# A change to a kernel

A Trainium2 kernel in raw Bass. Each change is traced through the code before it is run; then its result is given, and at the end why.

## The inputs

From the reference program:

~~~python
kernel_name = 'mk_seq_preln_d4_jaxref_r8_244b53'
~~~

The reference program's inputs, by name, type and shape:

~~~text
L0_attn_x: float32 [1, 2048, 128]
L0_attn_W_Q: float32 [16, 64, 128]
L0_attn_b_Q: float32 [16, 64]
L0_attn_W_K: float32 [16, 64, 128]
L0_attn_b_K: float32 [16, 64]
L0_attn_W_V: float32 [16, 64, 128]
L0_attn_b_V: float32 [16, 64]
L0_attn_W_O: float32 [16, 128, 64]
L0_attn_b_O: float32 [128]
L0_ffn_wg: float32 [128, 8]
L0_ffn_W: float32 [8, 128, 128]
L0_ffn_b: float32 [8, 128]
L1_attn_w_q: float32 [128, 1024]
L1_attn_w_k: float32 [128, 1024]
L1_attn_w_v: float32 [128, 1024]
L1_attn_w_u: float32 [1024, 128]
L1_attn_b_u: float32 [128]
L1_ffn_W_r: float32 [128, 128]
L1_ffn_W_k: float32 [128, 128]
L1_ffn_W_v: float32 [128, 128]
L1_ffn_mu_r: float32 [128]
L1_ffn_mu_k: float32 [128]
L2_attn_q_weight: float32 [128, 16, 8]
L2_attn_v_weight: float32 [128, 16, 8]
L2_attn_out_w: float32 [128, 128]
L2_attn_out_b: float32 [128]
L2_ffn_W1: float32 [512, 128]
L2_ffn_b1: float32 [512]
L2_ffn_W2: float32 [128, 512]
L2_ffn_b2: float32 [128]
L3_attn_ext_w1: float32 [5, 128, 64]
L3_attn_ext_b1: float32 [5, 64]
L3_attn_ext_w2: float32 [5, 64]
L3_attn_ext_b2: float32 [5]
L3_attn_qkv_w: float32 [128, 3072]
L3_attn_out_w: float32 [1024, 128]
L3_attn_out_b: float32 [128]
L3_attn_faw: float32 [16, 5]
L3_ffn_w1: float32 [512, 128]
L3_ffn_b1: float32 [512]
L3_ffn_w2: float32 [128, 512]
L3_ffn_b2: float32 [128]
~~~

## The kernel

This version passes the check below. Parts that the changes do not touch are left out, as marked.

~~~python
from contextlib import ExitStack
import numpy as np
import concourse.bass as bass
from concourse import mybir
F32 = mybir.dt.float32
F32R = mybir.dt.float32r
BF16 = mybir.dt.bfloat16
ALU = mybir.AluOpType
ACT = mybir.ActivationFunctionType
AX = mybir.AxisListType
P = 128
T = 2048
D = 128
NT = T // P
CH = 512
NC = T // CH
TPC = CH // P
HEADS, DH = 16, 64
PAIRS = HEADS // 2
QUADS = PAIRS // 2
E_EXP = 8
CAP = T // E_EXP
FF = 512
NJ = FF // P
EPS = 1e-5
# ... lines 26 to 31 left out
NF, FH = 5, 64
ROW_M, ROW_B, ROW_R, ROW_C = 0, 2, 4, 11
SCA, SCB, MAXB, OUT, MISC = 0, 2, 4, 6, 7
SLOT_BANK = (MISC, SCB, SCB + 1)
RING = 8
def at_least(engine, sem, value):
    if not (isinstance(value, int) and value <= 0):
        engine.wait_ge(sem, value)
def head(h2):
    return slice(h2 * DH, (h2 + 1) * DH)
class Layer:
    def __init__(self, n, causal, scale, biased, featured):
        self.n, self.causal, self.scale = n, causal, scale
        self.biased, self.featured = biased, featured
# ... lines 46 to 52 left out
        self.K = len(self.steps)
        self.G = self.K // 2
# ... lines 55 to 66 left out
        self.NS = self.sums_to[-1]
# ... lines 68 to 101 left out
        if causal:
# ... lines 103 to 107 left out
            op_at = ((4, 2), (7, 2), (10, 2), (12, 2))
        else:
# ... lines 110 to 114 left out
            op_at = ((6, 0), (10, 0), (14, 0), (18, 0))
        self.jobs = [(g - self.G, sl, kind, c) for (g, sl), (kind, c) in zip(qk_at, self.qk)]
# ... lines 117 to 125 left out
        for kind, c in self.qk[:ahead]:
# ... lines 127 to 129 left out
        while units or others or mts:
            while mts and (not units or units[0] >= self.chunk_units(mts[0])):
                self.opening.append(("job", "mt", mts.pop(0)))
            ready = not others or all(self.qk_needed(g[1]) <= 8 - sum(o[0] != "V" for o in others)
# ... lines 134 to 137 left out
                self.opening.append(("job", *others.pop(0)))
        self.n_open = len(early)
# ... lines 140 to 146 stand in the diff
        if not 0 <= x < self.G * PAIRS:
            return []
        return sorted((k % 2, n, u) for u, k in self.unit_at.items() for n in range(PAIRS)
                      if k // 2 + self.G * n == x and self.units[u][0][0] != "tile0")
    def tile0_in(self, x):
        found = [m for sl, m, u in self.units_in(x - 1) if self.featured and u == 1]
        return found[0] if found else None
# ... lines 154 to 162 stand in the diff
            if item[0] == "job":
                yield (*item, jobs % 4)
                jobs += 1
# ... lines 166 to 173 left out
    def chunk_units(self, c):
        return max(u for u, segs in enumerate(self.units) for g in segs
                   if g[0] == "seg" and g[1] // TPC == c and g[6]) + 1
    def k_needed(self, t):
        return (t // TPC if self.causal else NC - 1) + 1
# ... lines 179 to 184 stand in the diff
            return ctx.enter_context(nc.sbuf_tensor(name, shape, dt))
        def sem(name):
            return ctx.enter_context(nc.semaphore(name))
# ... lines 188 to 194 left out
        V = [sb(f"V_{p}", [P, NT, P]) for p in range(2)]
        auxQ = [sb(f"auxQ_{p}", [P, T], BF16) for p in range(2)]
        auxK = sb("auxK", [P, T], BF16)
        work = sb("work", [P, 2 * RING, CH])
        acc = sb("acc", [P, 2, 2, CH])
# ... lines 200 to 204 left out
        oT = sb("oT", [P, 2, CH])
# ... lines 206 to 209 left out
        den = rden
        wqk = [sb(f"wqk_{p}", [P, 2 * P]) for p in range(2)]
        wv = [sb(f"wv_{p}", [P, P]) for p in range(2)]
        wo = [sb(f"wo_{p}", [P, D]) for p in range(2)]
        bqk = sb("bqk", [P, 2, 2])
        bvT = sb("bvT", [P, PAIRS])
        ident = sb("ident", [P, P])
# ... lines 217 to 220 left out
        before = sb("before", [P, P])
        ones = sb("ones", [P, P])
        obias = sb("obias", [P, 6, D])
# ... lines 224 to 236 stand in the diff
        l2 = sb("l2", [P, 3, D])
        wm = sb("wm", [P, 4, FF])
        b1 = sb("b1", [P, 2, NJ])
# ... lines 240 to 247 left out
        fawT = sb("fawT", [NF, HEADS])
# ... lines 249 to 254 stand in the diff
        brow, fs = acc[0:HEADS, 0, 0, :], acc[0:NF, 0, 1, :]
        bparts = acc[0:HEADS, 1, 0, :].bitcast(BF16).rearrange("h (m q) -> h m q", m=2)
# ... lines 257 to 261 left out
        ps = ctx.enter_context(nc.psum_tensor("ps", [P, 8, CH], F32))
        def bank(b):
            return ps[:, b, :]
        def excess_of(slot):
            return over2 if slot else over
        yv = yT[:, 1:T + 1]
        const_in = sem("const_in")
        x_in = sem("x_in")
# ... lines 270 to 275 stand in the diff
        yt_psum = sem("yt_psum")
        yt_ready = sem("yt_ready")
        out_done = sem("out_done")
        A = [{k: sem(f"{k}_{L.n}") for k in (
# ... lines 280 to 317 left out
        cT_psum, cT_ready, xp_psum, xp_used, x_exp = (
            sem(s) for s in ("cT_psum", "cT_ready", "xp_psum", "xp_used", "x_exp"))
        mix_ready, r_psum, r_ready, k_psum, kr_ready, k_ready, mo_psum, mo_used = (
            sem(s) for s in ("mix_ready", "r_psum", "r_ready", "k_psum", "kr_ready", "k_ready",
                             "mo_psum", "mo_used"))
        l2_psum, l2_ready, lo_psum, lo_used = (
            sem(s) for s in ("l2_psum", "l2_ready", "lo_psum", "lo_used"))
        gam_in, gam_psum, wm_ready, wT_psum, wT_ready = (
            sem(s) for s in ("gam_in", "gam_psum", "wm_ready", "wT_psum", "wT_ready"))
        F = [{k: sem(f"{k}_{n}") for k in ("h_psum", "h_ready", "f_psum", "f_used")} for n in range(2)]
# ... lines 328 to 349 left out
        N_CONST = len(const_loads)
        @block.sync
        def _(sp):
# ... lines 353 to 429 left out
            sp.dma_start(wexp[:], a["L0_wexp"]).then_inc(const_in, 16)
            sp.wait_ge(A[0]["x_added"], NC * PAIRS)
            attention(LAYERS[1])
            sp.wait_ge(A[1]["x_added"], NC * PAIRS)
            sp.wait_ge(F[0]["f_psum"], NC)
            sp.dma_start(work[:, 8:8 + NC, :].rearrange("p c q -> p (c q)"), a["c_aux"]).then_inc(aux_in, 16)
            for c in range(NC):
                sp.wait_ge(br_ready, c + 1)
                sp.dma_start(brow_dram[:, c * CH:(c + 1) * CH], brow).then_inc(br_out, 16)
                sp.wait_ge(bp_ready, 2 * c + 2)
                sp.dma_start(bparts_dram[:, :, c * CH:(c + 1) * CH], bparts).then_inc(br_out, 16)
# ... lines 441 to 458 stand in the diff
                def mm(o, w, m, start, stop):
                    return pe.matmul(o, w, m, start=start, stop=stop, skip_group_check=True)
                def released(kind, h, c):
                    if kind in ("Q", "K"):
                        pe.wait_ge(s["lo_ready"], 8 * h + L.qk_index(kind, c) + 1)
                    elif kind == "V":
                        pe.wait_ge(s["v_ready"], NC * h + c + 1)
                    elif kind == "mt":
                        pe.wait_ge(s["mv_ready"], 2 * NC * h + 2 * c + 1)
                    elif kind == "den":
                        pe.wait_ge(s["den_ready"], NC * h + c + 1)
                    else:
                        pe.wait_ge(s["x_added"], NC * h + c + 1)
# ... lines 472 to 578 left out
                    at_least(pe, s["p_ready"], tiles - 1)
# ... lines 580 to 583 left out
                    at_least(pe, s["p_ready"], tiles)
# ... lines 585 to 593 left out
                        pe.wait_ge(s["p_ready"], tiles + 1)
# ... lines 595 to 600 left out
                        pe.wait_ge(s["p_ready"], tiles + 1)
                        scores(n, p, 2 * g + 1, 0)
                    pe.wait_ge(s["p_ready"], tiles + 2)
# ... lines 604 to 607 left out
                            pe.wait_ge(s["p_ready"], tiles + 3)
                        at_least(pe, s["top_ready"], L.NTOP * units[0][1] + L.tops_to[units[0][2]])
                        excess(m, m % 2, u, SCA if sl else MAXB)
                def column_block(x):
                    def jobs(slot):
# ... lines 613 to 627 left out
                def opening():
                    based = None
                    for what, kind, c, b in L.opening_items():
                        if kind == "mt" and based is not None:
                            base(0, 0, *based)
# ... lines 633 to 639 stand in the diff
                            job_at[b] = (kind, 0, c)
# ... lines 641 to 648 left out
                        based = (kind, b) if what == "unit" and L.units[kind][0][0] != "tile0" else None
# ... lines 650 to 655 stand in the diff
                for at in range(L.X):
# ... lines 657 to 666 stand in the diff
                pe.wait_ge(mask_ready, 1)
                m = small[:, 4, :, :].rearrange("p t e -> p (t e)")
# ... lines 669 to 679 stand in the diff
                b0 = 6 if t % 2 == 0 else 0
# ... lines 681 to 688 stand in the diff
                    if c >= 2:
                        pe.wait_ge(r_ready, c - 1)
                        pe.wait_ge(kr_ready, c - 1)
                    for t in range(TPC):
                        mm = pe.matmul(ps[:, c % 2, t * P:(t + 1) * P],
                                       work[:, c, t * P:(t + 1) * P], wmix[:, 0, :],
# ... lines 695 to 744 stand in the diff
                pe.matmul(ps[:, 0, 0:2], ones[:], gam[:, 0:2], start=True, stop=True).then_inc(gam_psum, 1)
                pe.wait_ge(wm_ready, 2)
                for m in range(2):
                    for j in range(NJ):
                        mm = pe.transpose(ps[:, 1 + m, j * P:(j + 1) * P], work[:, 4 + m, j * P:(j + 1) * P], ident[:])
                    mm.then_inc(wT_psum, 1)
                pe.wait_ge(bv_ready, 1)
                for u in range(PAIRS):
                    mm = pe.matmul(ps[:, 7, 0:D], bv_all[:, u, :], wo_all[:, u, :], start=(u == 0), stop=(u == PAIRS - 1))
                mm.then_inc(gam_psum, 1)
            def features():
                pe.wait_ge(fw_ready, 1)
                pe.transpose(ps[0:NF, 7, 0:HEADS], faw[:, 0:NF], ident[0:HEADS, 0:HEADS]).then_inc(fwT_psum, 1)
                pe.wait_ge(yt_ready, 7 * NC)
                for c in range(NC):
                    for m in range(3):
                        M = P if m < 2 else FH
# ... lines 762 to 766 left out
                    for m in range(3):
                        M = P if m < 2 else FH
                        mm = pe.matmul(ps[0:NF, 3, :], w2b[0:M, m, :], work[0:M, m, :], start=(m == 0), stop=(m == 2))
                    mm.then_inc(ft_psum, 1)
# ... lines 771 to 774 left out
                    pe.matmul(ps[0:HEADS, 4, :], fawT[:], fs, start=True, stop=True).then_inc(br_psum, 1)
# ... lines 776 to 810 stand in the diff
                def copy_out(h, c):
                    act.wait_ge(s["pv_done"], K * h + L.end[c])
                    at_least(act, s["on_ready"], NC * h + c - 1)
                    act.activation(oT[:, c % 2, :], bank(OUT), ACT.Copy).then_inc(s["o_ready"], 1)
                def sums(h, c, b):
                    act.wait_ge(s["den_psum"], NC * h + c + 1)
                    at_least(act, s["comp_in"], 32 * (NC * h + c))
                    at_least(act, s["on_ready"], NC * h + c)
                    act.activation(den[:], bank(b), ACT.Copy).then_inc(s["den_ready"], 1)
                def job(kind, h, c, p, b=MISC):
                    if kind in ("Q", "K"):
                        act.wait_ge(s["proj_ready"], 8 * h + L.qk_index(kind, c) + 1)
                        dst, w = (Qh, 0) if kind == "Q" else (Kh, 1)
                        act.activation(dst[p][:, c * CH:(c + 1) * CH], bank(b), ACT.Identity,
                                       bias=bqk[:, p, w:w + 1]).then_inc(s["hi_ready"], 1)
# ... lines 826 to 831 left out
                def cycle(x):
                    n, g = x // L.G, x % L.G
                    def jobs(slot):
# ... lines 835 to 837 left out
                    if L.main(x):
                        for j in range(4):
# ... lines 840 to 846 left out
                                act.wait_ge(s["pv_done"], (tile - RING) // 2 + 1)
                            b = SCB if j % 2 else SCA
                            act.activation(work[:, 2 * e:2 * e + 2, q0:CH], ps[:, b:b + 2, q0:CH], ACT.Exp,
                                           scale=L.scale).then_inc(s["p_ready"], 1)
                    for slot in range(2):
# ... lines 852 to 858 left out
                        jobs(slot)
# ... lines 860 to 865 stand in the diff
                            job(kind, 0, c, 0, b)
                        elif L.units[kind][0][0] != "tile0":
                            w = L.units[kind][-1][2] + L.units[kind][-1][4] * P
                            act.wait_ge(s["md_ready"], L.relus_to[kind] + 1)
                            act.activation(excess_of(int(b != MAXB))[:, :, 0:w], ps[:, b:b + 2, 0:w], ACT.Relu)\
                                .then_inc(s["relu_ready"], 1)
# ... lines 872 to 902 stand in the diff
                for m in range(3):
                    M = P if m < 2 else FH
# ... lines 905 to 907 left out
                    act.activation(work[0:M, m, :], ps[0:M, m, :], ACT.Gelu, bias=bext[0:M, m:m + 1]).then_inc(ft_ready, 1)
                act.wait_ge(ft_psum, 4 * c + 4)
                act.activation(fs, ps[0:NF, 3, :], ACT.Sigmoid, bias=b2ext[:]).then_inc(ft_ready, 1)
                act.wait_ge(br_psum, c + 1)
                if c >= 1:
                    act.wait_ge(br_out, 32 * c)
# ... lines 914 to 924 stand in the diff
                pool.memset(auxQ[p][:], 0.0)
# ... lines 926 to 936 left out
            def cuts(L):
                s = A[L.n]
                K = L.K
# ... lines 940 to 951 left out
                def cycle(x):
                    if L.main(x):
                        for j in range(4):
                            tile = 4 * x + j
                            _, q0, diag = L.steps[2 * (x % L.G) + j // 2][1][j % 2]
                            if diag:
                                e = tile % RING
                                o = work[:, 2 * e:2 * e + 2, q0:q0 + P]
                                pool.wait_ge(s["p_ready"], tile + 1)
# ... lines 961 to 964 left out
                for what, u, _, b in L.opening_items():
                    if what == "unit":
# ... lines 967 to 973 stand in the diff
            def link(ins):
# ... lines 975 to 997 stand in the diff
                def job(kind, h, c, p, b=MISC):
                    cols = slice(c * CH, (c + 1) * CH)
                    if kind in ("Q", "K"):
                        dve.wait_ge(s["hi_ready"], 8 * h + L.qk_index(kind, c) + 1)
                        hi, lo, w = (Qh[p], Ql[p], 0) if kind == "Q" else (Kh[p], Kl[p], 1)
                        dve.scalar_tensor_tensor(lo[:, cols], bank(b), bqk[:, p, w:w + 1], hi[:, cols].bitcast(F32),
                                                 ALU.add, ALU.subtract).then_inc(s["lo_ready"], 1)
                        if kind == "K":
                            tiles = Kh[p][:].bitcast(F32).rearrange("p (n two k) -> p n two k", two=2, k=P)
                            dve.tensor_tensor(Kd[p][:, c * (CH // 2):(c + 1) * (CH // 2)].rearrange("p (n k) -> p n k", k=P),
                                              tiles[:, 2 * c:2 * c + 2, 1 - L.base, :], tiles[:, 2 * c:2 * c + 2, L.base, :],
                                              ALU.subtract).then_inc(s["kd_ready"], 1)
                    elif kind == "mt":
# ... lines 1011 to 1016 left out
                        else:
                            dve.tensor_scalar(mval[:], top, -1.0, None, ALU.mult).then_inc(s["mv_ready"], 1)
# ... lines 1019 to 1021 left out
                        dve.wait_ge(s["mv_ready"], 2 * NC * h + 2 * c + 2)
# ... lines 1023 to 1028 stand in the diff
                def inverse(h, c):
                    dve.wait_ge(s["comp_in"], 32 * (NC * h + c + 1))
                    dve.reciprocal(rcomp[:], dcomp[:]).then_inc(s["inv_ready"], 1)
                def normalise(h, c):
                    dve.wait_ge(s["rden_in"], 32 * (NC * h + c + 1))
                    dve.wait_ge(s["o_ready"], NC * h + c + 1)
                    at_least(dve, s["op_ready"], NC * h + c)
                    dve.tensor_tensor(oN[:], oT[:, c % 2, :], rden[:], ALU.mult).then_inc(s["on_ready"], 1)
# ... lines 1037 to 1039 left out
                def add(n, k, m):
                    c, tiles = L.steps[k]
# ... lines 1042 to 1054 left out
                    else:
                        _, two, q0 = op
# ... lines 1057 to 1061 left out
                        dve.tensor_tensor(o, o, work[:, slots[two]:slots[two] + 2, q0:CH], ALU.add).then_inc(s["acc_ready"], 1)
# ... lines 1063 to 1083 left out
                def cycle(x):
# ... lines 1085 to 1087 left out
                    def jobs(slot):
# ... lines 1089 to 1108 left out
                    for which in sums[1:2]:
                        add(*which)
                    jobs(1)
# ... lines 1112 to 1127 stand in the diff
                dve.wait_ge(const_in, 16 * N_CONST)
                for m in range(2):
# ... lines 1130 to 1164 left out
            def experts():
# ... lines 1166 to 1194 left out
                link(dve.tensor_scalar(sm[2], sm[1], float(CAP), None, ALU.is_lt))
                link(dve.tensor_tensor(sm[0], sm[2], sm[4], ALU.mult))
# ... lines 1197 to 1202 stand in the diff
                    for e in range(E_EXP):
# ... lines 1204 to 1212 stand in the diff
                        link(dve.tensor_scalar(mixed[:], cur, mu[:, m:m + 1], None, ALU.mult))
                        t1 = mixed[:]
                        dve.scalar_tensor_tensor(work[:, 4 * m + c, :], prev, mu[:, 2 + m:3 + m], t1,
                                                 ALU.mult, ALU.add).then_inc(mix_ready, 1)
                        dve.wait_ge(mix_ready, 2 * c + m + 1)
# ... lines 1218 to 1238 stand in the diff
                    ins = dve.tensor_tensor(xs, xs, bank(b0 + c).rearrange("p (t d) -> p t d", d=D), ALU.add)
                    if done is not None:
# ... lines 1241 to 1246 stand in the diff
                dve.wait_ge(ex_ready, 2)
                link(dve.tensor_reduce(faw[:, 6:7], faw[:, 0:NF], AX.X, ALU.add))
                link(dve.reciprocal(faw[:, 7:8], faw[:, 6:7]))
# ... lines 1250 to 1255 stand in the diff
                    dve.tensor_copy(bparts[:, 0, :], brow).then_inc(bp_ready, 1)
                    dve.wait_ge(bp_ready, 2 * c + 1)
                    dve.tensor_tensor(bparts[:, 1, :], brow, bparts[:, 0, :], ALU.subtract).then_inc(bp_ready, 1)
            def auxiliary_rows():
                dve.wait_ge(aux_in, 16)
                aux = work[:, 8:8 + NC, :].rearrange("p c q -> p (c q)")
                for h2 in range(2):
                    for p in range(2):
                        dve.tensor_copy(auxQ[p][head(h2), :], aux[0:DH, :])
                    dve.tensor_copy(auxK[head(h2), :], aux[DH:P, :])
                    ins = dve.tensor_copy(mk0[head(h2), :], aux[DH:P, 0:P])
                link(ins)
                for h2 in range(2):
                    ins = dve.memset(mk0[h2 * DH:h2 * DH + ROW_R, :], 0.0)
                ins.then_inc(aux_ready, 1)
                dve.wait_ge(aux_ready, 1)
            dve.memset(yT[:, 0:1], 0.0)
            dve.memset(ones[:], 1.0).then_inc(consts_ready, 1)
# ... lines 1274 to 1276 left out
            dve.tensor_scalar(mu[:, 2:4], mu[:, 0:2], -1.0, 1.0, ALU.mult, ALU.add)
            for m in range(3):
# ... lines 1279 to 1302 stand in the diff
    i = np.arange(P)
# ... lines 1304 to 1328 left out
def laid_out(i):
# ... lines 1330 to 1346 left out
    tiles = lambda w: w.reshape(NJ, P, D).transpose(1, 0, 2).reshape(P, FF)
# ... lines 1348 to 1350 left out
    def hidden(w):
        o = np.zeros((3 * P,), np.float32)
        o[:NF * FH] = w.reshape(-1)
        return o.reshape(3, P).T
# ... lines 1355 to 1370 left out
~~~

## The check

Each version is built for the chip and then run in the instruction-level simulator with its race detector on. The run must end, and the outputs must be finite and agree with the reference within bounds. A version can fail by a data race, a semaphore race, a deadlock, NaN or inf, wrong values, a read of memory that it has not written, or a refusal by the build. The simulator fills memory that was never written with NaN and refuses most reads of bytes that still belong to an earlier tile. The race detector takes semaphore waits and drains, with what follows from them, as order. Queue order serves between TensorE's matmuls and transposes, except in the row-tile case below; on another engine it does not order a compute instruction's write after an earlier compute instruction's read, whatever the distance. It also counts as data races, when nothing orders them, two engines on one PSUM bank and 32-partition quadrant, reads included; two matmuls from different row tiles of one tiling mode into one bank and quadrant; and two Pool instructions in which different Q7 cores both read or both write the same 16 partitions, the cores being counted from each operand's start partition. A wait on an engine's compute instruction covers its earlier compute instructions. Most reads of SBUF or PSUM bytes last written under another tensor's name are refused, padding included.

## Change 1, to the kernel above

~~~diff
--- before.py
+++ after.py
@@ -140,7 +140,9 @@
         self.mul_at = [(g + 2, c) for c, (g, _) in enumerate(den_at)]
         self.inv_at = [(g + 1, c) for c, (g, _) in enumerate(den_at)]
         self.out_at = [(k // 2, c) for c, k in enumerate(self.end)]
-        self.X = self.G * PAIRS + 3
+        self.X = self.G * PAIRS + 1
+        self.stat_at = [(g + 1, c) for c, (g, _) in enumerate(op_at) if c < NC - 1]
+        self.norm_at = [(g + 2, c) for c, (g, _) in enumerate(op_at) if c < NC - 1]
     def main(self, x):
         return x < self.G * PAIRS
     def units_in(self, x):
@@ -154,9 +156,16 @@
     def jobs_in(self, x):
         if x < 0:
             return []
-        return sorted((sl, kind, n, c) for g, sl, kind, c in self.jobs for n in range(PAIRS) if g + self.G * n == x)
+        return sorted((sl, kind, n, c) for g, sl, kind, c in self.jobs for n in range(PAIRS)
+                      if g + self.G * n == x and not (kind in ("den", "op") and self.closing(n, c)))
+    def closing(self, n, c):
+        return n == PAIRS - 1 and c == NC - 1
+    def norms_in(self, table, x):
+        g = x - self.G * (PAIRS - 1)
+        return [c for at, c in table if at == g or (g > self.G and at > self.G)]
     def due(self, table, x):
-        return [(n, c) for g, c in table for n in range(PAIRS) if g + self.G * n == x]
+        return [(n, c) for g, c in table for n in range(PAIRS)
+                if g + self.G * n == x and not (table is not self.out_at and self.closing(n, c))]
     def opening_items(self):
         jobs, units = 0, 0
         for item in self.opening:
@@ -179,6 +188,8 @@
 LAYERS = [Layer(0, False, 0.125, True, False), Layer(1, True, 1.0 / 64, False, False),
           Layer(2, False, 0.125, False, True)]
 LN_OF = [0, 2, 6]
+NEXT_LN = [1, 3, 7]
+LN_BANK = [7, 4, 4, 4, 0, 0, 0, 4]
 def program(nc, a, out):
     with ExitStack() as ctx:
         def sb(name, shape, dt=F32):
@@ -224,13 +235,13 @@
         stats = sb("stats", [P, NT, 6])
         mv = sb("mv", [P, NT, 2])
         sd = sb("sd", [P, NT])
+        rcol = sb("rcol", [P, 2 * TPC])
         rstd = sb("rstd", [P, NT])
         wg = sb("wg", [P, E_EXP])
         wexp = sb("wexp", [P, E_EXP, D])
         bexp = sb("bexp", [E_EXP, D])
         first = sb("first", [P, E_EXP])
         few = sb("few", [P, 4, NT])
-        coefT = sb("coefT", [E_EXP, 2, P])
         wmix = sb("wmix", [P, 3, D])
         mu = sb("mu", [P, 4])
         wl2 = sb("wl2", [P, 5, D])
@@ -249,6 +260,7 @@
         brow_dram = nc.dram_tensor("bias_rows", [HEADS, T], F32, kind="Internal").ap()
         bparts_dram = nc.dram_tensor("bias_parts", [HEADS, 2, T], BF16, kind="Internal").ap()
         rden_dram = nc.dram_tensor("inverse_sums", [2, CH], F32, kind="Internal").ap()
+        coefT = acc[0:E_EXP].rearrange("e a b q -> e (a b q)")
         wt = work[:, 8:12, :]
         mixed, wtmp = oN, oN
         small = over[:].rearrange("p m (n t e) -> p (m n) t e", t=NT, e=E_EXP)
@@ -270,6 +282,7 @@
         dve_step = sem("dve_step")
         consts_ready = sem("consts_ready")
         bv_ready = sem("bv_ready")
+        xb_ready = sem("xb_ready")
         var_ready = sem("var_ready")
         sd_ready = sem("sd_ready")
         yn_ready = sem("yn_ready")
@@ -441,18 +454,21 @@
             sp.wait_ge(br_out, 32 * NC)
             sp.wait_ge(aux_ready, 1)
             attention(LAYERS[2])
-            sp.wait_ge(F[1]["f_used"], NC)
-            sp.dma_start(out.rearrange("b (t p) d -> p (b t) d", p=P), x[:]).then_inc(out_done, 16)
-            sp.wait_ge(out_done, 16)
+            for c in range(NC):
+                sp.wait_ge(F[1]["f_used"], c + 1)
+                sp.dma_start(out.rearrange("b (t p) d -> p (b t) d", p=P)[:, c * TPC:(c + 1) * TPC, :],
+                             x[:, c * TPC:(c + 1) * TPC, :]).then_inc(out_done, 16)
+            sp.wait_ge(out_done, 16 * NC)
         @block.tensor
         def _(pe):
-            def layernorm(k):
-                for t in range(NT):
+            def norm(k, c):
+                at_least(pe, yt_ready, k * NC + c)
+                for t in range(c * TPC, (c + 1) * TPC):
                     pe.wait_ge(yn_ready, k * NT + t + 1)
-                    mm = pe.transpose(ps[:, t // TPC, (t % TPC) * P:(t % TPC + 1) * P],
-                                      work[:, t // TPC, (t % TPC) * P:(t % TPC + 1) * P], ident[:])
-                    if t % TPC == TPC - 1:
-                        mm.then_inc(yt_psum, 1)
+                    mm = pe.transpose(ps[:, LN_BANK[k], (t % TPC) * P:(t % TPC + 1) * P], V[0][:, t, :], ident[:])
+                mm.then_inc(yt_psum, 1)
+            def add_bias(o, n):
+                return pe.matmul(o, ones[0:1, :], obias[0:1, n, :], start=False, stop=True, skip_group_check=True)
             def attention(L):
                 s = A[L.n]
                 K, U = L.K, L.U
@@ -633,7 +649,7 @@
                             based = None
                         if what == "job":
                             if kind != "mt":
-                                pe.wait_ge(yt_ready, NC * LN_OF[L.n] + max(c, b) + 1)
+                                pe.wait_ge(yt_ready, NC * LN_OF[L.n] + c + 1)
                             if job_at[b] is not None:
                                 released(*job_at[b])
                             job(kind, 0, c, 0, b)
@@ -650,6 +666,25 @@
                     if based is not None:
                         base(0, 0, *based)
                     pe.wait_ge(s["v_ready"], NC)
+                def closing():
+                    n, c = PAIRS - 1, NC - 1
+                    if job_at[MISC] is not None:
+                        released(*job_at[MISC])
+                    pe.wait_ge(s["acc_ready"], L.NS * PAIRS)
+                    for t in range(TPC):
+                        for h2 in range(2):
+                            ins = mm(ps[:, MISC, 2 * t + h2:2 * t + h2 + 1], acc[:, c % 2, h2, t * P:(t + 1) * P], ones[:, 0:1],
+                                     True, True)
+                    ins.then_inc(s["den_psum"], 1)
+                    pe.wait_ge(s["p_ready"], 2 * K * PAIRS)
+                    pe.wait_ge(s["o_ready"], NC * PAIRS)
+                    for t in range(TPC):
+                        for h2 in range(2):
+                            ins = mm(ps[:, SCA + h2, t * P:(t + 1) * P], oT[head(h2), c % 2, t * P:(t + 1) * P],
+                                     wo[n % 2][head(h2), :], True, True)
+                    ins.then_inc(s["op_ready"], 1)
+                    for chunk in range(NC):
+                        norm(NEXT_LN[L.n], chunk)
                 job_at = [None] * 8
                 opening()
                 job_at = [None] * 8
@@ -657,10 +692,10 @@
                     if L.main(at):
                         row_block(at)
                     column_block(at)
+                closing()
             def experts():
-                pe.wait_ge(yt_ready, 2 * NC)
-                pe.wait_ge(const_in, 16 * N_CONST + 16)
                 for t in range(NT):
+                    pe.wait_ge(yt_ready, NC + t // TPC + 1)
                     mm = pe.matmul(ps[:, 0, t * E_EXP:(t + 1) * E_EXP], yv[:, t * P:(t + 1) * P], wg[:],
                                    start=True, stop=True)
                 mm.then_inc(lg_ready, 1)
@@ -669,11 +704,17 @@
                 pe.matmul(ps[:, 1, 0:P], before[:], m, start=True, stop=True)
                 pe.matmul(ps[:, 2, 0:P], ones[:], m, start=True, stop=True).then_inc(lg_ready, 1)
                 pe.wait_ge(mask_ready, 2)
+                for c in range(NC):
+                    at_least(pe, cT_ready, c - 1)
+                    for t in range(c * TPC, (c + 1) * TPC):
+                        mm = pe.transpose(ps[0:E_EXP, 3 + c % 2, (t % TPC) * P:(t % TPC + 1) * P], small[:, 5, t, :], ident[:])
+                    mm.then_inc(cT_psum, 1)
+                pe.wait_ge(const_in, 16 * N_CONST + 16)
                 for t in range(NT):
-                    pe.transpose(ps[0:E_EXP, 3 + t % 2, 0:P], small[:, 5, t, :], ident[:]).then_inc(cT_psum, 1)
-                    if t >= 1:
-                        expert_tile(t - 1)
-                expert_tile(NT - 1)
+                    expert_tile(t)
+                    if t % TPC == 1 and t > TPC:
+                        norm(2, t // TPC - 1)
+                norm(2, NC - 1)
             def expert_tile(t):
                 if t >= 2:
                     pe.wait_ge(x_exp, E_EXP * (t - 2) + E_EXP)
@@ -681,8 +722,9 @@
                 for k in range(2):
                     pe.matmul(bank(b0 + k), yv[:, t * P:(t + 1) * P],
                               wexp[:, 4 * k:4 * k + 4, :].rearrange("p e f -> p (e f)"), start=True, stop=True)
-                pe.wait_ge(cT_ready, t + 1)
-                pe.matmul(ps[:, 5 if t % 2 == 0 else 2, 0:D], coefT[:, t % 2, :], bexp[:], start=True, stop=True).then_inc(xp_psum, 1)
+                pe.wait_ge(cT_ready, t // TPC + 1)
+                pe.matmul(ps[:, 5 if t % 2 == 0 else 2, 0:D], coefT[:, t * P:(t + 1) * P], bexp[:], start=True, stop=True)\
+                    .then_inc(xp_psum, 1)
             def channel_mix():
                 for c in range(NC):
                     pe.wait_ge(mix_ready, 2 * c + 2)
@@ -695,50 +737,62 @@
                                        start=True, stop=True)
                     mm.then_inc(r_psum, 1)
                     pe.matmul(bank(2 + c % 2), wmix[:, 1, :], work[:, 4 + c, :], start=True, stop=True).then_inc(k_psum, 1)
+                    if c < 3:
+                        l2_weight(c)
                     if c >= 1:
                         mix_out(c - 1)
+                pe.wait_ge(l2_ready, 3)
                 mix_out(NC - 1)
+                pe.wait_ge(r_ready, NC)
+                for c in range(NC):
+                    norm(4, c)
+                    l2_attention(c)
+                for c in range(NC):
+                    norm(5, c)
             def mix_out(c):
                 pe.wait_ge(k_ready, c + 1)
                 for t in range(TPC):
                     mm = pe.matmul(ps[:, 4 + c, t * P:(t + 1) * P], work[:, 4 + c, t * P:(t + 1) * P], wmix[:, 2, :],
                                    start=True, stop=True)
                 mm.then_inc(mo_psum, 1)
-            def l2_attention():
-                pe.matmul(ps[:, 4, 0:D], wl2[:, 0, :], wl2[:, 1, :], start=True, stop=True).then_inc(l2_psum, 1)
-                pe.wait_ge(l2_ready, 1)
-                pe.matmul(ps[:, 5, 0:D], l2[:, 0, :], wl2[:, 2, :], start=True, stop=True).then_inc(l2_psum, 1)
-                pe.wait_ge(l2_ready, 2)
-                pe.matmul(ps[:, 6, 0:D], l2[:, 1, :], wl2[:, 3, :], start=True, stop=True).then_inc(l2_psum, 1)
-                pe.wait_ge(l2_ready, 3)
-                for c in range(NC):
-                    pe.wait_ge(yt_ready, 4 * NC + c + 1)
-                    for t in range(TPC):
-                        mm = pe.matmul(ps[:, c, t * P:(t + 1) * P], yv[:, (c * TPC + t) * P:(c * TPC + t + 1) * P],
-                                       l2[:, 2, :], start=True, stop=True)
-                    mm.then_inc(lo_psum, 1)
-            def mlp(n, k):
+            def l2_weight(m):
+                at_least(pe, l2_ready, m)
+                left = (wl2[:, 0, :], l2[:, 0, :], l2[:, 1, :])[m]
+                pe.matmul(ps[:, 7, 0:D], left, wl2[:, m + 1, :], start=True, stop=True).then_inc(l2_psum, 1)
+            def l2_attention(c):
+                pe.wait_ge(yt_ready, 4 * NC + c + 1)
+                for t in range(TPC):
+                    o = ps[:, 4 + c, t * P:(t + 1) * P]
+                    pe.matmul(o, yv[:, (c * TPC + t) * P:(c * TPC + t + 1) * P], l2[:, 2, :], start=True, stop=False)
+                    mm = add_bias(o, 2)
+                mm.then_inc(lo_psum, 1)
+            def mlp(n, k, bias, after=None):
                 s = F[n]
                 for c in range(NC):
                     pe.wait_ge(yt_ready, k * NC + c + 1)
                     for j in range(NJ):
                         m = c * NJ + j
-                        if m >= 4:
-                            pe.wait_ge(s["h_ready"], m - 3)
-                        else:
-                            pe.wait_ge(yt_ready, k * NC + m + 1)
-                        pe.matmul(bank(m % 4), wm[:, 2 * n, j * P:(j + 1) * P], yv[:, c * CH:(c + 1) * CH],
+                        if m >= 3:
+                            pe.wait_ge(s["h_ready"], m - 2)
+                        pe.matmul(bank(1 + m % 3), wm[:, 2 * n, j * P:(j + 1) * P], yv[:, c * CH:(c + 1) * CH],
                                   start=True, stop=True).then_inc(s["h_psum"], 1)
                     if c >= 1:
-                        mlp_out(n, c - 1)
-                mlp_out(n, NC - 1)
-            def mlp_out(n, c):
+                        mlp_out(n, c - 1, bias)
+                    if c >= 2 and after is not None:
+                        norm(after, c - 2)
+                mlp_out(n, NC - 1, bias)
+                if after is not None:
+                    norm(after, NC - 2)
+                    norm(after, NC - 1)
+            def mlp_out(n, c, bias):
                 s = F[n]
                 pe.wait_ge(s["h_ready"], NJ * (c + 1))
                 for t in range(TPC):
+                    o = ps[:, 4 + c, t * P:(t + 1) * P]
                     for j in range(NJ):
-                        mm = pe.matmul(ps[:, 4 + c, t * P:(t + 1) * P], work[:, j * 4 + c, t * P:(t + 1) * P],
-                                       wm[:, 2 * n + 1, j * P:(j + 1) * P], start=(j == 0), stop=(j == NJ - 1))
+                        pe.matmul(o, work[:, j * 4 + c, t * P:(t + 1) * P], wm[:, 2 * n + 1, j * P:(j + 1) * P],
+                                  start=(j == 0), stop=False)
+                    mm = add_bias(o, bias)
                 mm.then_inc(s["f_psum"], 1)
             def weights():
                 pe.wait_ge(gam_in, 1)
@@ -776,35 +830,29 @@
             pe.wait_ge(const_in, 16 * N_CONST)
             pe.wait_ge(consts_ready, 1)
             weights()
-            layernorm(0)
+            for chunk in range(NC):
+                norm(0, chunk)
             pe.wait_ge(cleared, 3)
             pe.wait_ge(masks_ready, 1)
             attention(LAYERS[0])
-            layernorm(1)
-            pe.wait_ge(yt_ready, 2 * NC)
             experts()
-            layernorm(2)
+            pe.wait_ge(yt_ready, 3 * NC)
             attention(LAYERS[1])
-            layernorm(3)
             channel_mix()
-            layernorm(4)
-            l2_attention()
-            layernorm(5)
-            mlp(0, 5)
-            layernorm(6)
+            mlp(0, 5, 3, after=6)
             features()
             pe.wait_ge(aux_ready, 1)
             attention(LAYERS[2])
-            layernorm(7)
-            mlp(1, 7)
+            mlp(1, 7, 5)
         @block.scalar
         def _(act):
-            def layernorm(k):
-                act.wait_ge(var_ready, k + 1)
-                act.activation(sd[:], stats[:, :, 0], ACT.Sqrt).then_inc(sd_ready, 1)
-                for c in range(NC):
-                    act.wait_ge(yt_psum, k * NC + c + 1)
-                    act.activation(yv[:, c * CH:(c + 1) * CH], bank(c), ACT.Copy).then_inc(yt_ready, 1)
+            def deviations(k, c):
+                ts = slice(c * TPC, (c + 1) * TPC)
+                act.wait_ge(var_ready, k * NC + c + 1)
+                act.activation(sd[:, ts], stats[:, ts, 0], ACT.Sqrt).then_inc(sd_ready, 1)
+            def norm(k, c):
+                act.wait_ge(yt_psum, k * NC + c + 1)
+                act.activation(yv[:, c * CH:(c + 1) * CH], bank(LN_BANK[k]), ACT.Copy).then_inc(yt_ready, 1)
             def attention(L):
                 s = A[L.n]
                 K, U = L.K, L.U
@@ -860,6 +908,8 @@
                     for m, c in L.due(L.out_at, x):
                         copy_out(m, c)
                     jobs(2)
+                    for c in L.norms_in(L.norm_at, x):
+                        deviations(NEXT_LN[L.n], c)
                 def opening():
                     for what, kind, c, b in L.opening_items():
                         if what == "job":
@@ -872,31 +922,49 @@
                 opening()
                 for at in range(L.X):
                     cycle(at)
-            layernorm(0)
+                k = NEXT_LN[L.n]
+                for c in L.norms_in(L.norm_at, L.X):
+                    deviations(k, c)
+                norm(k, 0)
+                norm(k, 1)
+                deviations(k, 3)
+                norm(k, 2)
+                norm(k, 3)
+            for chunk in range(NC):
+                deviations(0, chunk)
+                norm(0, chunk)
             attention(LAYERS[0])
-            layernorm(1)
             act.wait_ge(dl_ready, 1)
             act.activation(small[:, 2, :, :], small[:, 1, :, :], ACT.Exp).then_inc(ex_ready, 1)
-            for t in range(NT):
-                act.wait_ge(cT_psum, t + 1)
-                if t >= 2:
-                    act.wait_ge(xp_psum, t - 1)
-                act.activation(coefT[:, t % 2, :], ps[0:E_EXP, 3 + t % 2, 0:P], ACT.Copy).then_inc(cT_ready, 1)
-            layernorm(2)
+            for c in range(NC):
+                act.wait_ge(cT_psum, c + 1)
+                act.activation(coefT[:, c * CH:(c + 1) * CH], ps[0:E_EXP, 3 + c % 2, :], ACT.Copy).then_inc(cT_ready, 1)
+            for chunk in range(NC):
+                deviations(2, chunk)
+                norm(2, chunk)
             attention(LAYERS[1])
-            layernorm(3)
             for c in range(NC):
                 act.wait_ge(r_psum, c + 1)
                 act.activation(work[:, 8 + c, :], bank(c % 2), ACT.Sigmoid).then_inc(r_ready, 1)
                 act.wait_ge(k_psum, c + 1)
                 act.activation(work[:, 12 + c, :], bank(2 + c % 2), ACT.Relu).then_inc(kr_ready, 1)
-            layernorm(4)
-            layernorm(5)
-            for m in range(NC * NJ):
-                act.wait_ge(F[0]["h_psum"], m + 1)
-                c, j = m // NJ, m % NJ
-                act.activation(work[:, j * 4 + c, :], bank(m % 4), ACT.Relu, bias=b1[:, 0, j:j + 1]).then_inc(F[0]["h_ready"], 1)
-            layernorm(6)
+            for k in (4, 5):
+                for c in range(NC):
+                    deviations(k, c)
+                    norm(k, c)
+            def hidden(n, f, after=None):
+                for m in range(NC * NJ):
+                    act.wait_ge(F[n]["h_psum"], m + 1)
+                    c, j = m // NJ, m % NJ
+                    act.activation(work[:, j * 4 + c, :], bank(1 + m % 3), f, bias=b1[:, n, j:j + 1]).then_inc(F[n]["h_ready"], 1)
+                    if after is not None and j == NJ - 1 and c >= 2:
+                        deviations(after, c - 2)
+                        norm(after, c - 2)
+                if after is not None:
+                    for c in (NC - 2, NC - 1):
+                        deviations(after, c)
+                        norm(after, c)
+            hidden(0, ACT.Relu, after=6)
             act.wait_ge(dl_ready, 2)
             act.activation(faw[:, 0:NF], faw[:, 0:NF], ACT.Exp).then_inc(ex_ready, 1)
             for c in range(NC):
@@ -914,11 +982,7 @@
                     act.wait_ge(bp_ready, 2 * c)
                 act.activation(brow, ps[0:HEADS, 4, :], ACT.Copy, scale=1.0 / LAYERS[2].scale).then_inc(br_ready, 1)
             attention(LAYERS[2])
-            layernorm(7)
-            for m in range(NC * NJ):
-                act.wait_ge(F[1]["h_psum"], m + 1)
-                c, j = m // NJ, m % NJ
-                act.activation(work[:, j * 4 + c, :], bank(m % 4), ACT.Gelu, bias=b1[:, 1, j:j + 1]).then_inc(F[1]["h_ready"], 1)
+            hidden(1, ACT.Gelu)
         @block.gpsimd
         def _(pool):
             for p in range(2):
@@ -967,7 +1031,15 @@
                         cut_unit(0, u, int(b != MAXB))
                 for at in range(L.X):
                     cycle(at)
+            def biased(n, k):
+                for c in range(NC):
+                    pool.wait_ge(yn_ready, k * NT + (c + 1) * TPC)
+                    xs = x[:, c * TPC:(c + 1) * TPC, :]
+                    pool.tensor_tensor(xs, xs, obias[:, n:n + 1, :].to_broadcast([P, TPC, D]), ALU.add).then_inc(xb_ready, 1)
+            biased(0, 0)
+            biased(1, 2)
             cuts(LAYERS[1])
+            biased(4, 6)
         @block.vector
         def _(dve):
             steps = [0]
@@ -975,23 +1047,23 @@
                 steps[0] += 1
                 ins.then_inc(dve_step, 1)
                 dve.wait_ge(dve_step, steps[0])
-            def layernorm(k, bias=None):
-                for t in range(NT):
+            def variances(c):
+                tiles = range(c * TPC, (c + 1) * TPC)
+                ts = slice(c * TPC, (c + 1) * TPC)
+                for t in tiles:
                     ins = dve.bn_stats(stats[:, t, :], x[:, t, :])
                 link(ins)
-                for t in range(NT):
+                for t in tiles:
                     ins = dve.bn_aggr(mv[:, t, :], stats[:, t, :])
                 link(ins)
-                dve.tensor_scalar(stats[:, :, 0], mv[:, :, 1], EPS, None, ALU.add).then_inc(var_ready, 1)
-                dve.wait_ge(sd_ready, k + 1)
-                link(dve.reciprocal(rstd[:], sd[:]))
-                for t in range(NT):
-                    ins = dve.tensor_scalar(work[:, t // TPC, (t % TPC) * P:(t % TPC + 1) * P], x[:, t, :],
-                                            mv[:, t, 0:1], rstd[:, t:t + 1], ALU.subtract, ALU.mult)
-                    ins.then_inc(yn_ready, 1)
-                if bias is not None:
-                    dve.wait_ge(yn_ready, (k + 1) * NT)
-                    link(dve.tensor_tensor(x[:], x[:], obias[:, bias:bias + 1, :].to_broadcast([P, NT, D]), ALU.add))
+                dve.tensor_scalar(stats[:, ts, 0], mv[:, ts, 1], EPS, None, ALU.add).then_inc(var_ready, 1)
+            def norm(k, c):
+                ts = slice(c * TPC, (c + 1) * TPC)
+                dve.wait_ge(sd_ready, k * NC + c + 1)
+                link(dve.reciprocal(rstd[:, ts], sd[:, ts]))
+                for t in range(c * TPC, (c + 1) * TPC):
+                    dve.tensor_scalar(V[0][:, t, :], x[:, t, :], mv[:, t, 0:1], rstd[:, t:t + 1], ALU.subtract, ALU.mult)\
+                        .then_inc(yn_ready, 1)
             def attention(L):
                 s = A[L.n]
                 K, U = L.K, L.U
@@ -1023,6 +1095,8 @@
                         dve.tensor_tensor(mrow[:, c % 2, 1, :], mval[:], mrow[:, c % 2, 0, :], ALU.subtract)                            .then_inc(s["mt_ready"], 1)
                     elif kind == "op":
                         dve.wait_ge(s["op_ready"], NC * h + c + 1)
+                        if h == 0:
+                            dve.wait_ge(xb_ready, NC * L.n + c + 1)
                         xs = x[:, c * TPC:(c + 1) * TPC, :]
                         dve.tensor_tensor(xs, xs, bank(b).rearrange("p (t d) -> p t d", d=D), ALU.add)\
                             .then_inc(s["x_added"], 1)
@@ -1112,16 +1186,46 @@
                     for which in sums[2:-1]:
                         add(*which)
                     jobs(2)
+                    for c in L.norms_in(L.stat_at, x):
+                        next_variances(c)
+                    for c in L.norms_in(L.norm_at, x):
+                        next_norm(c)
                 def opening():
                     for what, kind, c, b in L.opening_items():
                         if what == "job":
                             job(kind, 0, c, 0, b)
                         else:
                             tops(0, kind, b, int(b != MAXB))
+                def next_variances(c):
+                    dve.wait_ge(s["x_added"], NC * (PAIRS - 1) + c + 1)
+                    variances(c)
+                def next_norm(c):
+                    dve.wait_ge(s["pv_done"], K * (PAIRS - 1))
+                    norm(NEXT_LN[L.n], c)
+                def closing():
+                    for c in L.norms_in(L.stat_at, L.X):
+                        next_variances(c)
+                    for c in L.norms_in(L.norm_at, L.X):
+                        next_norm(c)
+                    c = NC - 1
+                    dve.wait_ge(s["den_psum"], NC * PAIRS)
+                    link(dve.reciprocal(rcol[:], ps[:, MISC, 0:2 * TPC]))
+                    dve.wait_ge(s["op_ready"], NC * PAIRS)
+                    dve.wait_ge(s["x_added"], NC * PAIRS - 1)
+                    for h2 in range(2):
+                        for t in range(TPC):
+                            xs = x[:, c * TPC + t, :]
+                            ins = dve.scalar_tensor_tensor(xs, ps[:, SCA + h2, t * P:(t + 1) * P], rcol[:, 2 * t + h2:2 * t + h2 + 1],
+                                                           xs, ALU.mult, ALU.add)
+                        if h2 == 0:
+                            link(ins)
+                    ins.then_inc(s["x_added"], 1)
+                    next_variances(c)
+                    next_norm(c)
                 opening()
                 for at in range(L.X):
                     cycle(at)
-                dve.wait_ge(s["x_added"], NC * PAIRS)
+                closing()
             def abs_sum(o, w):
                 return dve.tensor_reduce(o, w, AX.X, ALU.add, apply_absolute_value=True)
             def weights():
@@ -1197,6 +1301,10 @@
                 dve.tensor_tensor(sm[5], sm[0], sm[3], ALU.mult).then_inc(mask_ready, 1)
                 dve.wait_ge(mask_ready, 2)
                 for t in range(NT):
+                    if t and t % TPC == 0:
+                        variances(t // TPC - 1)
+                    if t > TPC and t % TPC == 1:
+                        norm(2, t // TPC - 1)
                     dve.wait_ge(xp_psum, t + 1)
                     b0 = 6 if t % 2 == 0 else 0
                     link(dve.tensor_tensor(x[:, t, :], x[:, t, :], ps[:, 5 if t % 2 == 0 else 2, 0:D], ALU.add))
@@ -1204,9 +1312,11 @@
                         dve.scalar_tensor_tensor(x[:, t, :], ps[:, b0 + e // 4, (e % 4) * D:(e % 4 + 1) * D],
                                                  sm[5][:, t, e:e + 1], x[:, t, :], ALU.mult, ALU.add).then_inc(x_exp, 1)
                         dve.wait_ge(x_exp, t * E_EXP + e + 1)
+                variances(NC - 1)
+                norm(2, NC - 1)
             def channel_mix():
-                dve.wait_ge(yt_ready, 4 * NC)
                 for c in range(NC):
+                    dve.wait_ge(yt_ready, 3 * NC + c + 1)
                     cur = yT[:, 1 + c * CH:1 + (c + 1) * CH]
                     prev = yT[:, c * CH:(c + 1) * CH]
                     for m in range(2):
@@ -1218,21 +1328,27 @@
                 for c in range(NC):
                     dve.wait_ge(kr_ready, c + 1)
                     dve.tensor_tensor(work[:, 4 + c, :], work[:, 12 + c, :], work[:, 12 + c, :], ALU.mult).then_inc(k_ready, 1)
-                for c in range(NC):
-                    dve.wait_ge(mo_psum, c + 1)
-                    dve.wait_ge(r_ready, c + 1)
-                    link(dve.tensor_tensor(work[:, 12 + c, :], bank(4 + c), work[:, 8 + c, :], ALU.mult))
-                    xs = x[:, c * TPC:(c + 1) * TPC, :]
-                    link(dve.tensor_tensor(xs, xs, work[:, 12 + c, :].rearrange("p (t d) -> p t d", d=D), ALU.add))
-            def l2_attention():
-                dve.wait_ge(l2_psum, 1)
-                dve.scalar_tensor_tensor(l2[:, 0, :], ps[:, 4, 0:D], float(8) ** -0.5, wl2[:, 4, :],
-                                         ALU.mult, ALU.mult).then_inc(l2_ready, 1)
-                for m in range(2):
-                    dve.wait_ge(l2_psum, 2 + m)
-                    dve.tensor_copy(l2[:, 1 + m, :], ps[:, 5 + m, 0:D]).then_inc(l2_ready, 1)
-                add_out(lo_psum, 0)
-            def add_out(ready, b0, done=None):
+                    if c < 3:
+                        l2_weight(c)
+                    if c >= 1:
+                        mixed_in(c - 1)
+                mixed_in(NC - 1)
+            def mixed_in(c):
+                dve.wait_ge(mo_psum, c + 1)
+                dve.wait_ge(r_ready, c + 1)
+                link(dve.tensor_tensor(work[:, 12 + c, :], bank(4 + c), work[:, 8 + c, :], ALU.mult))
+                xs = x[:, c * TPC:(c + 1) * TPC, :]
+                link(dve.tensor_tensor(xs, xs, work[:, 12 + c, :].rearrange("p (t d) -> p t d", d=D), ALU.add))
+                variances(c)
+                norm(4, c)
+            def l2_weight(m):
+                dve.wait_ge(l2_psum, m + 1)
+                if m == 0:
+                    dve.scalar_tensor_tensor(l2[:, 0, :], ps[:, 7, 0:D], float(8) ** -0.5, wl2[:, 4, :],
+                                             ALU.mult, ALU.mult).then_inc(l2_ready, 1)
+                else:
+                    dve.tensor_copy(l2[:, m, :], ps[:, 7, 0:D]).then_inc(l2_ready, 1)
+            def add_out(ready, b0, done=None, after=None):
                 for c in range(NC):
                     dve.wait_ge(ready, c + 1)
                     xs = x[:, c * TPC:(c + 1) * TPC, :]
@@ -1241,6 +1357,9 @@
                         ins.then_inc(done, 1)
                     else:
                         link(ins)
+                    if after is not None:
+                        variances(c)
+                        norm(after, c)
             def features():
                 link(dve.tensor_reduce(faw[:, 5:6], faw[:, 0:NF], AX.X, ALU.max))
                 dve.tensor_scalar(faw[:, 0:NF], faw[:, 0:NF], faw[:, 5:6], None, ALU.subtract).then_inc(dl_ready, 1)
@@ -1250,6 +1369,7 @@
                 dve.tensor_scalar(faw[:, 0:NF], faw[:, 0:NF], faw[:, 7:8], None, ALU.mult).then_inc(fw_ready, 1)
                 dve.wait_ge(fwT_psum, 1)
                 dve.tensor_copy(fawT[:], ps[0:NF, 7, 0:HEADS]).then_inc(fw_ready, 1)
+                auxiliary_rows()
                 for c in range(NC):
                     dve.wait_ge(br_ready, c + 1)
                     at_least(dve, br_out, 32 * c)
@@ -1279,24 +1399,18 @@
                 dve.tensor_scalar(w2b[:, m, :], w2m[:, m, :], w2ext[:, m:m + 1], None, ALU.mult)
             dve.wait_ge(x_in, 16)
             dve.wait_ge(cleared, 3)
-            layernorm(0, bias=0)
+            for chunk in range(NC):
+                variances(chunk)
+                norm(0, chunk)
             attention(LAYERS[0])
-            layernorm(1)
             experts()
             link(dve.memset(bqk[:], 0.0))
-            layernorm(2, bias=1)
             attention(LAYERS[1])
-            layernorm(3)
             channel_mix()
-            layernorm(4, bias=2)
-            l2_attention()
-            layernorm(5, bias=3)
-            add_out(F[0]["f_psum"], 4)
-            layernorm(6, bias=4)
+            add_out(lo_psum, 4, after=5)
+            add_out(F[0]["f_psum"], 4, after=6)
             features()
-            auxiliary_rows()
             attention(LAYERS[2])
-            layernorm(7, bias=5)
             add_out(F[1]["f_psum"], 4, done=F[1]["f_used"])
 def constants():
     f = np.float32
~~~

### Trace

**Step 1. Hunks in order.**
- Layer tables: `self.X` becomes `G*PAIRS + 1`; `stat_at` and `norm_at` are added for c < 3.
- `jobs_in` drops the den and op jobs of the closing chunk (n=7, c=3), and `due` drops that chunk, except for `out_at`; `norms_in` is new.
- Module level: `NEXT_LN`, `LN_BANK`. Allocation: `rcol` is added, `coefT` becomes a view of `acc`, semaphore `xb_ready` is added.
- SP: the output store is split into four chunks, `out_done` reaching 64.
- PE: `norm(k, c)` transposes from `V[0]` into one bank; `add_bias` is a K=1 matmul; the opening's yt wait drops `max(c, b)`; `closing` is new (banks 7, 0, 1); experts, `channel_mix`, l2, mlp and the main sequence are rearranged.
- ACT: `deviations` and `norm` per chunk, batched `coefT`, and `hidden` on banks 1 to 3.
- Pool: `biased` adds `obias` to `x`.
- DVE: `variances` and `norm` per chunk into `V[0]`, `closing`, interleaved experts and `channel_mix`, `mixed_in`, and `add_out(..., after)`.

**Step 2. Do the closing counts meet?** With `closing(7,3)` removed from the tables, the normal op jobs give 31 `x_added` and 31 `op_ready`. PE `closing` adds one `den_psum` and one `op_ready`, and DVE `closing` adds one `x_added`. The DVE waits `den_psum` 32, `op_ready` 32 and `x_added` 31, all reachable. `copy_out(7,3)` stays through `out_at` and gives `o_ready` 32. SP's attention body is left out, so whether it still waits for `den_ready` 32 cannot be read; nothing is rested on it.

**Step 3. Are the banks of `closing` free?** Banks 0 and 1 are rewritten after `pe.wait_ge(s["p_ready"], 2 * K * PAIRS)`, which covers ACT's exp reads. The two heads use row halves 0–63 and 64–127 but go to `SCA + h2`, two different banks, so no two row tiles share a bank. Bank 4 for `norm(1, c)` follows the waits on `p_ready` and `acc_ready`, which cover ACT's and DVE's earlier reads. No conflict appears.

**Step 4. Is `V[0]` free as staging?** `next_norm` waits `s["pv_done"], K * (PAIRS - 1)`, so heads 0 to 6 are finished and head 7 uses `V[1]`. Rewriting in norm 5 follows `lo_psum`, a PE increment after `norm(4, c)`'s transposes. Both accesses are ordered.

**Step 5. Pool's `biased`.** It writes `x` chunk c after `yn_ready` k·16 + 4(c+1), which covers the norm's reads. Head 0's op waits `xb_ready` 4·L.n + c + 1; the calls raise it to 4, 8 and 12, matching n = 0, 1, 2.

**Step 6. Experts and norm 2.** Does `norm(2, 0)` overwrite bank 4 before ACT has copied the chunk-3 `cT` out of it? PE waits `yn_ready` 33. The DVE's `norm(2,0)` needed `sd_ready` 9, which ACT raises after all four `coefT` copies, so the write is ordered. Progress: at t=4 the DVE runs `variances(0)`; at t=5 it runs `norm(2,0)`; PE reaches `norm(2,0)` after tile 5, which needs only `x_exp` of tile 3. The same shape repeats at t=9 and t=13, and it advances.

**Step 7. `channel_mix`, first trips.** Before it, norms 0 to 3 have left `yt_psum`, `var_ready` and `sd_ready` at 16. The DVE does all mixes, raising `mix_ready` to 8.
- PE c=0: r, k, `l2_weight(0)`. ACT gives `r_ready` 1 and `kr_ready` 1.
- DVE c=0: `k_ready` 1 and `l2_ready` 1.
- PE c=1: r, k, `l2_weight(1)` on `l2_ready` 1, then `mix_out(0)` on `k_ready` 1.
- DVE c=1: `k_ready` 2, `l2_ready` 2, then `mixed_in(0)`: `mo_psum` 1 is met, `variances(0)` gives `var_ready` 17, and `norm(4, 0)` waits `sd_ready` 17.

Can ACT give 17? It must first finish its four-trip r/k loop. PE c=2 passes on `l2_ready` 2 and `k_ready` 2 (`mix_out(1)`); PE c=3 issues r and k before `mix_out(2)`. ACT therefore finishes that loop and performs `deviations(4, 0)`: `sd_ready` is 17. The DVE goes on.

**Step 8. The next trip, c=2.** The DVE raises `k_ready` to 3 and runs `l2_weight(2)`, giving `l2_ready` 3. Then `mixed_in(c - 1)` is `mixed_in(1)`: `mo_psum` 2 is met, `var_ready` becomes 18, and `norm(4, 1)` executes `dve.wait_ge(sd_ready, k * NC + c + 1)` with value 18.

ACT's code here is `for c in range(NC): deviations(k, c)` followed by `norm(k, c)`. After `deviations(4, 0)` it sits in `norm(4, 0)` at `act.wait_ge(yt_psum, k * NC + c + 1)`, value 17. `deviations(4, 1)`, the only source of `sd_ready` 18, stands behind that wait.

Who raises `yt_psum` to 17? PE's `norm(4, 0)`, which stands after the whole c loop, `pe.wait_ge(l2_ready, 3)` and `mix_out(NC - 1)`. PE passes `mix_out(2)` on `k_ready` 3, then `mix_out(3)` executes `pe.wait_ge(k_ready, c + 1)`, value 4.

`k_ready` 4 comes from the DVE's trip c=3, behind its blocked `norm(4, 1)`. The cycle is closed: DVE waits for ACT (`sd_ready` 18), ACT for PE (`yt_psum` 17), PE for DVE (`k_ready` 4).

**Step 9. Could another increment break the cycle?** `sd_ready` is raised only in `deviations`, `yt_psum` only in PE `norm`, and `k_ready` only in the DVE's square; Pool and SP raise none of them in the printed lines. The Trainium skill's architecture page says each engine runs its own instruction stream and synchronises only by semaphores, so a blocked stream cannot skip ahead. No timing avoids the cycle.

**Step 10. Remaining places.** `mlp` uses banks 1 to 3 with `h_ready` m−2, which frees the right bank. In `add_out(..., after=6)` ACT's chunk order matches PE's placement of `norm(after, c - 2)`. `add_bias` mixes `skip_group_check=True` with ordinary group starts; the Trainium skill does not say how a builder treats that, and no fault is drawn from it.

**Step 11. Weighing.** The layers before `channel_mix` show no printed race or count error. The three-engine cycle at `norm(4, 1)` is certain on every schedule and comes before any output is stored. The forecast is a hang in `channel_mix`, with DVE at `sd_ready` 18, ACT at `yt_psum` 17 and PE at `k_ready` 4.

Verdict before the run: it deadlocks (chance of passing: 3 in 100).

### Result

The version failed with a data race.

~~~text
RaceCondition: Single-core race (core 0)
READ(bqk) without proper synchronization with prior op WRITE(bqk) which is DVE instruction #2178, but this READ is only synchronized with DVE instructions through #2177.
Prior Instruction I-41257 : DVE Memset out=[dt.float32@bqk_set:[[4, 128], [1, 4]]] mode=Const constant=0  update:S[dve_step]++1
Current Instruction I-31796 : ACT Activation wait:S[proj_ready_1]>=1 out=[dt.float32r@Qh_0_set:[[2048, 128], [1, 512]]] in=[dt.float32@ps_set:[[4096, 128], [1, 512]], dt.float32@bqk_set:[[4, 128], [1, 1]], 1, 0] func=ActivationFunctionType.Identity  update:S[hi_ready_1]++1
~~~

## Why change 1 failed

Another version passed the same check. Against the failing version:

~~~diff
--- before.py
+++ after.py
@@ -763,7 +763,8 @@
                 pe.wait_ge(yt_ready, 4 * NC + c + 1)
                 for t in range(TPC):
                     o = ps[:, 4 + c, t * P:(t + 1) * P]
-                    pe.matmul(o, yv[:, (c * TPC + t) * P:(c * TPC + t + 1) * P], l2[:, 2, :], start=True, stop=False)
+                    pe.matmul(o, yv[:, (c * TPC + t) * P:(c * TPC + t + 1) * P], l2[:, 2, :], start=True, stop=False,
+                              skip_group_check=True)
                     mm = add_bias(o, 2)
                 mm.then_inc(lo_psum, 1)
             def mlp(n, k, bias, after=None):
@@ -791,7 +792,7 @@
                     o = ps[:, 4 + c, t * P:(t + 1) * P]
                     for j in range(NJ):
                         pe.matmul(o, work[:, j * 4 + c, t * P:(t + 1) * P], wm[:, 2 * n + 1, j * P:(j + 1) * P],
-                                  start=(j == 0), stop=False)
+                                  start=(j == 0), stop=False, skip_group_check=True)
                     mm = add_bias(o, bias)
                 mm.then_inc(s["f_psum"], 1)
             def weights():
@@ -1330,9 +1331,8 @@
                     dve.tensor_tensor(work[:, 4 + c, :], work[:, 12 + c, :], work[:, 12 + c, :], ALU.mult).then_inc(k_ready, 1)
                     if c < 3:
                         l2_weight(c)
-                    if c >= 1:
-                        mixed_in(c - 1)
-                mixed_in(NC - 1)
+                for c in range(NC):
+                    mixed_in(c)
             def mixed_in(c):
                 dve.wait_ge(mo_psum, c + 1)
                 dve.wait_ge(r_ready, c + 1)
@@ -1403,8 +1403,8 @@
                 variances(chunk)
                 norm(0, chunk)
             attention(LAYERS[0])
+            link(dve.memset(bqk[:], 0.0))
             experts()
-            link(dve.memset(bqk[:], 0.0))
             attention(LAYERS[1])
             channel_mix()
             add_out(lo_psum, 4, after=5)
~~~

The cause is the line `link(dve.memset(bqk[:], 0.0))`, left after `experts()`. Its `link` raises `dve_step`, on which only DVE waits in the printed code. Previously `layernorm(2, bias=1)` followed the memset. Its `yn_ready` increments came after the link's wait, PE waited on them, and ACT's projection read followed. The change moved that work into `experts()`, ending with `norm(2, NC - 1)`, so the last increment towards layer 1 now precedes the memset.

PE's `pe.wait_ge(yt_ready, 3 * NC)` descends only from those norms. Layer 1's first Q job on ACT waits `proj_ready_1` >= 1 and reads `bqk` as bias. It is therefore ordered behind DVE #2177, likely the last normalise, but not behind memset #2178.

The repair puts the memset before `experts()`. Every norm 2 increment then follows its linked wait, which cures the race.

The rule comes from the message, and the architecture page agrees: engines run independently and meet only through semaphores. A chip carries the same hazard, since a late memset would let ACT read layer 0's bias. The memset is queued directly behind the last normalise and ACT's read is several hops away, so a wrong value may be rare (not run).

The trace in hindsight. No step visited the memset. Step 1 names "the main sequence" only for PE and does not note that, on DVE, `layernorm(2, bias=1)` vanished from between `link(dve.memset(bqk[:], 0.0))` and `attention(LAYERS[1])`. Step 6 followed norm 2 into `experts()` but did not ask what its old position had ordered. Step 11 then stated that the layers before `channel_mix` show no printed race, which is false. The ACT line with `bias=bqk[:, p, w:w + 1]`, its `proj_ready` wait and the main DVE sequence were enough to show it.

The cycle of steps 7 to 9 recounts correctly: `sd_ready` 18, `yt_psum` 17, `k_ready` 4. It lies after layer 1's attention, so the race came first and the hang was not run. The passing version lacks it: its separate `for c in range(NC): mixed_in(c)` lets `k_ready` reach 4 before any norm 4 wait. The error was calling that cycle the first fault.

To carry over. When a block that signals other engines is moved ahead of a kept write, check each cross-engine reader of that write for an increment issued after it; a same-engine link such as `dve_step` orders no other engine.
